# A change to a kernel

A Trainium2 kernel in raw Bass. Each change is traced through the code before it is run; then its result is given, and at the end why.

## The inputs

From the reference program:

~~~python
kernel_name = 'mk_recurrent_d2_jaxref_r8_273d60'
~~~

The reference program's inputs, by name, type and shape:

~~~text
L0_attn_x: float32 [2, 1024, 128]
L0_attn_w_qkv: float32 [128, 3072]
L0_attn_b_qkv: float32 [3072]
L0_attn_w_out: float32 [1024, 128]
L0_attn_b_out: float32 [128]
L0_ffn_router_w: float32 [128, 16]
L0_ffn_router_bias: float32 [16]
L0_ffn_expert_gate_w: float32 [15, 128, 64]
L0_ffn_expert_up_w: float32 [15, 128, 64]
L0_ffn_expert_down_w: float32 [15, 64, 128]
L0_ffn_conv_w: float32 [64, 128, 3]
L0_ffn_shared_up_w: float32 [128, 64]
L0_ffn_shared_down_w: float32 [64, 128]
L1_attn_gamma: float32 [128]
L1_attn_w_qkv: float32 [128, 3072]
L1_attn_w_out: float32 [1024, 128]
L1_ffn_w1_w: float32 [512, 128]
L1_ffn_w1_s: float32 [512]
L1_ffn_w2_w: float32 [512, 128]
L1_ffn_w2_s: float32 [512]
L1_ffn_h1_w: float32 [512, 512]
L1_ffn_h1_s: float32 [512]
L1_ffn_h2_w: float32 [512, 512]
L1_ffn_h2_s: float32 [512]
L1_ffn_w3_w: float32 [128, 512]
L1_ffn_w3_s: float32 [128]
~~~

## The kernel

This version passes the check below. Parts that the changes do not touch are left out, as marked.

~~~python
import math
from contextlib import ExitStack
import concourse.bass as bass
from concourse import mybir
F32 = mybir.dt.float32
F32R = mybir.dt.float32r
ACT = mybir.ActivationFunctionType
ALU = mybir.AluOpType
AX_X = mybir.AxisListType.X
P = 128
SEQS, LEN = 2, 1024
TOKENS = SEQS * LEN
CH = 512
CHUNKS = TOKENS // CH
HALVES = LEN // CH
HEADS, HD = 16, 64
PAIRS = HEADS // 2
STEPS = SEQS * PAIRS
KT = LEN // P
TT = CH // P
EXPERTS = 16
EPAIRS = EXPERTS // 2
HALO = 2
# ... lines 24 to 30 stand in the diff
RMS_EPS = 1e-12
SCALE = HD ** -0.5
CW = 128
LO = 32
KB = 1024
W_QK = 2 * P
W_V = W_QK + P
class Place:
    def __init__(self, nc, ctx, tag=""):
        self.nc, self.ctx, self.tag = nc, ctx, tag
    def sb(self, name, shape, dt=F32):
        return self.ctx.enter_context(self.nc.sbuf_tensor(self.tag + name, shape, dt))
    def ps(self, name, shape):
        return self.ctx.enter_context(self.nc.psum_tensor(self.tag + name, shape, F32))
    def sem(self, name):
        return self.ctx.enter_context(self.nc.semaphore(self.tag + name))
    def banks(self, *tiles):
        with ExitStack() as ctx:
            return [ctx.enter_context(self.nc.psum_tensor(n, shape, F32)) for n, shape in tiles]
class Region:
    def __init__(self, nc, start):
        self.nc, self.at = nc, -(-start // 32) * 32
    def sb(self, name, shape, dt=F32):
        t = self.nc.alloc_sbuf_tensor_at(name, shape, dt, offset=self.at)
        self.at += -(-4 * math.prod(shape[1:]) // 32) * 32
        return t
class Const:
    pass
def tile(t):
    return slice(t * P, t * P + P)
def first_norm(nc, c, a, x, xn, eps, weights_t, moe_w, sel, head_w, s_in, s_in2, s_head):
    with ExitStack() as ctx:
        at = Place(nc, ctx)
        SENT = 8
        ALL = TOKENS // P
# ... lines 66 to 70 left out
        top = at.sb("top", [P, ALL])
        sh = at.sb("sh", [P, ALL, EXPERTS])
        ex = at.sb("ex", [P, ALL, EXPERTS])
        sm = at.sb("sm", [P, ALL])
# ... lines 75 to 81 left out
        mask = at.sb("mask", [P, ALL, EXPERTS])
# ... lines 83 to 90 left out
        s_raw, s_l = at.sem("s_raw"), at.sem("s_l")
        s_fill, s_mean, s_cen, s_sq, s_var, s_sd, s_rs = (
            at.sem(n) for n in ("s_fill", "s_mean", "s_cen", "s_sq", "s_var", "s_sd", "s_rs"))
        s_spread, s_cur, s_logits, s_keep, s_lg, s_whi = (
            at.sem(n) for n in ("s_spread", "s_cur", "s_logits", "s_keep", "s_lg", "s_whi"))
        s_route, s_rex, s_turn, s_pad = (at.sem(n) for n in ("s_route", "s_rex", "s_turn", "s_pad"))
# ... lines 97 to 99 left out
        def quarter(t, i):
            size = t.shape[1] // CHUNKS
            return t[:, i * size:(i + 1) * size]
        def wide(v):
            return v[:, :].unsqueeze(2).to_broadcast([P, ALL, EXPERTS])
        with nc.Block() as block:
            @block.sync
            def _(sp):
                for i in range(2):
                    sp.dma_start(x[:, i, :], a["x"][:, i * CH:i * CH + CH]).then_inc(s_in, 16)
                sp.dma_start(c.ident[:, :], a["ident"]).then_inc(s_in, 16)
                for i in range(2, CHUNKS):
                    sp.dma_start(x[:, i, :], a["x"][:, i * CH:i * CH + CH]).then_inc(s_in2, 16)
                sp.dma_start(c.cols[:, :], a["cols"]).then_inc(s_in2, 16)
                sp.dma_start(rw[:, :], a["rw"]).then_inc(s_l, 16)
                sp.dma_start(rb[:, :, :], a["rb"].rearrange("p (t n) -> p t n", t=TT)).then_inc(s_l, 16)
# ... lines 116 to 123 stand in the diff
                pool.memset(eps[:, :], LN_EPS).then_inc(s_fill, 1)
                pool.memset(c.ones[:, :], 1.0)
                pool.memset(xn[:, 0, 0:HALO], 0.0)
                pool.memset(xn[:, HALVES, 0:HALO], 0.0)
                pool.memset(pr[:, :, EXPERTS:], -2.0)
                pool.memset(cm[:, :, EXPERTS + 1:LO], 0.0)
                pool.memset(cm[:, :, LO + EXPERTS:], 0.0)
                pool.memset(cm[:, :, EXPERTS:EXPERTS + 1], 1.0).then_inc(s_fill, 1)
                pool.wait_ge(s_raw, 16 * (len(raw) + 1))
                for i in range(CHUNKS):
                    pool.tensor_copy(quarter(sel, i), quarter(sel_raw, i))
                    for n, (hi, _) in moe_w.items():
# ... lines 136 to 143 left out
            def _(pe):
# ... lines 145 to 181 left out
            def _(act):
                act.wait_ge(s_fill, 1)
                for first in (0, 2):
                    both = (first, first + 1)
                    for i in both:
                        act.wait_ge(s_cen, i + 1)
                        act.activation(squares[i % 2][:, :], centred[i % 2][:, :], ACT.Square).then_inc(s_sq, 1)
                    for i in both:
                        act.wait_ge(s_var, i + 1)
                        act.activation(norm[i % 2][:, :], n_ps[i % 2][:, 0:TT], ACT.Sqrt, bias=eps[:, :]).then_inc(s_sd, 1)
                    for i in both:
                        act.wait_ge(s_cur, i + 1)
                        act.activation(xn[:, i, HALO:], cur[i % 2][:, :], ACT.Copy).then_inc(s_keep, 1)
                act.wait_ge(s_route, ROUTE["sh"])
                act.activation(ex[:, :, :], sh[:, :, :], ACT.Exp).then_inc(s_rex, 1)
            @block.vector
            def _(dve):
                for first in (0, 2):
# ... lines 200 to 204 left out
                    for i in both:
                        dve.wait_ge(s_sd, i + 1)
                        dve.reciprocal(inverse[i % 2][:, :], norm[i % 2][:, :]).then_inc(s_rs, 1)
# ... lines 208 to 220 left out
                dve.reduce_max(top[:, :], lg[:, :, :], AX_X).then_inc(s_route, 1)
                dve.wait_ge(s_route, ROUTE["sh0"])
                dve.tensor_tensor(sh[:, :, :], lg[:, :, :], wide(top), ALU.subtract).then_inc(s_route, 1)
                dve.wait_ge(s_rex, 1)
                dve.reduce_sum(sm[:, :], ex[:, :, :], AX_X).then_inc(s_route, 1)
                dve.wait_ge(s_route, ROUTE["sm"])
                dve.reciprocal(rsm[:, :], sm[:, :]).then_inc(s_route, 1)
                dve.wait_ge(s_route, ROUTE["rsm"])
                dve.tensor_tensor(pr[:, :, E], ex[:, :, :], wide(rsm), ALU.mult).then_inc(s_route, 1)
                dve.wait_ge(s_route, ROUTE["pr"])
                dve.sem_inc(s_pad, 1)
# ... lines 232 to 237 left out
                dve.sem_inc(s_pad, 1)
# ... lines 239 to 241 left out
                dve.reduce_sum(two[:, :], m8[:, :, 0:2], AX_X).then_inc(s_route, 1)
                dve.wait_ge(s_route, ROUTE["two"])
                dve.tensor_scalar(two_eps[:, :], two[:, :], 1e-6, None, ALU.add).then_inc(s_route, 1)
                dve.wait_ge(s_route, ROUTE["two_eps"])
                dve.reciprocal(rtwo[:, :], two_eps[:, :]).then_inc(s_route, 1)
                dve.tensor_scalar(mask[:, :, :], rep[:, :, E], 0.0, None, ALU.is_lt).then_inc(s_route, 1)
                dve.wait_ge(s_route, ROUTE["mask"])
                dve.tensor_tensor(wt[:, :, :], mask[:, :, :], pr[:, :, E], ALU.mult).then_inc(s_route, 1)
                dve.wait_ge(s_route, ROUTE["wt"])
                dve.tensor_tensor(cw[:, :, :], wt[:, :, :], wide(rtwo), ALU.mult).then_inc(s_route, 1)
                dve.wait_ge(s_route, ROUTE["cw"])
                dve.tensor_copy(cm[:, :, E].bitcast(F32R), cw[:, :, :]).then_inc(s_route, 1)
                dve.wait_ge(s_route, ROUTE["hi"])
                dve.tensor_tensor(cm[:, :, LO:LO + EXPERTS].bitcast(F32R), cw[:, :, :], cm[:, :, E], ALU.subtract)\
                   .then_inc(s_route, 1)
# ... lines 257 to 460 stand in the diff
    g_ps, u_ps, w_ps = ([t[:, :] for t in banks[2 * i:2 * i + 2]] for i in range(3))
    y_ps, n_ps = (t[:, :] for t in banks[6:])
    x_hi, x_lo = ([only.sb(f"xm_{part}{i}", [P, HALO + CH], F32R) for i in range(2)] for part in ("hi", "lo"))
    sg, su = ([only.sb(f"{n}{i}", [P, CH]) for i in range(2)] for n in ("sg", "su"))
    RING = 4
    h = [only.sb(f"h{i}", [P, CH]) for i in range(RING)]
    h_hi, h_lo = ([only.sb(f"h{i}{part}", [P, CH], F32R) for i in range(RING)] for part in ("hi", "lo"))
    gcol = keep.sb("gcol", [P, 1])
    own, gate, res, new = (keep.sb(n, [P, CH]) for n in ("own", "gate", "res", "new"))
    centred, squares, rsquares = (keep.sb(n, [P, CH]) for n in ("n1cen", "n1sq", "r1sq"))
    norm, inverse, rnorm, rclip, rinverse = (keep.sb(n, [P, TT]) for n in ("n1norm", "n1inv", "r1norm", "r1clip", "r1inv"))
    s_g, s_u, s_w, s_sg, s_su, s_h, s_hhi, s_hlo, s_y = (
        at.sem(n) for n in ("s_g", "s_u", "s_w", "s_sg", "s_su", "s_h", "s_hhi", "s_hlo", "s_y"))
    s_xhi, s_xlo, s_w8, s_own, s_sum, s_gate, s_gated, s_new = (
        at.sem(n) for n in ("s_xhi", "s_xlo", "s_w8", "s_own", "s_sum", "s_gate", "s_gated", "s_new"))
    s_mean, s_cen, s_sq, s_var, s_sd, s_rs, s_spread, s_xn = (
        at.sem(n) for n in ("s_mean", "s_cen", "s_sq", "s_var", "s_sd", "s_rs", "s_spread", "s_xn"))
    s_rsq, s_rvar, s_rsd, s_rclip, s_rrs, s_rspread, s_xr, s_xrhi, s_xrlo = (
        at.sem(n) for n in ("s_rsq", "s_rvar", "s_rsd", "s_rclip", "s_rrs", "s_rspread", "s_xr", "s_xrhi", "s_xrlo"))
    s_gcol = at.sem("s_gcol")
    ALL = CHUNKS * EPAIRS
# ... lines 482 to 519 left out
    def scalar_norm(act, kn, name):
        if name == "gate":
            act.wait_ge(s_sum, kn + 1)
# ... lines 523 to 526 left out
        elif name == "sd":
            act.wait_ge(s_var, kn + 1)
            act.activation(norm[:, :], n_ps[:, 0:TT], ACT.Sqrt, bias=eps[:, :]).then_inc(s_sd, 1)
        elif name == "rsq":
            act.wait_ge(s_xn, kn + 1)
            act.activation(rsquares[:, :], xn[:, kn, now], ACT.Square).then_inc(s_rsq, 1)
        elif name == "rsd":
            act.wait_ge(s_rvar, kn + 1)
            act.activation(rnorm[:, :], n_ps[:, 0:TT], ACT.Sqrt).then_inc(s_rsd, 1)
        elif name == "xr_hi":
            act.wait_ge(s_xr, kn + 1)
            act.activation(xr_hi[:, kn, :], xr[:, kn, :], ACT.Copy).then_inc(s_xrhi, 1)
    def vector_norm(dve, kn, name):
        if name == "sum":
            dve.wait_ge(s_y, (kn + 1) * EPAIRS)
            dve.wait_ge(s_own, kn + 1)
            dve.tensor_tensor(res[:, :], own[:, :], y_ps, ALU.add).then_inc(s_sum, 1)
        elif name == "gated":
            dve.wait_ge(s_gate, kn + 1)
            dve.scalar_tensor_tensor(out=new[:, :], in0=c.y[:, kn * CH:kn * CH + CH], scalar=c.cols[:, 0:1],
                                     in1=gate[:, :], op0=ALU.add, op1=ALU.mult).then_inc(s_gated, 1)
        elif name == "new":
            dve.wait_ge(s_gated, kn + 1)
            dve.tensor_tensor(x[:, kn, :], x[:, kn, :], new[:, :], ALU.add).then_inc(s_new, 1)
# ... lines 551 to 661 left out
    def gpsimd(pool, n):
        k, e = n // EPAIRS, n % EPAIRS
        t = n - 1
        if 0 <= t < ALL:
            r = t % RING
            if t >= RING:
                pool.wait_ge(s_y, t - RING + 1)
            pool.wait_ge(s_hhi, t + 1)
            pool.tensor_tensor(h_lo[r][:, :], h[r][:, :], h_hi[r][:, :].bitcast(F32), ALU.subtract).then_inc(s_hlo, 1)
        if e == 2 and k + 1 < CHUNKS:
            pool.wait_ge(s_xhi, k + 2)
            pool.tensor_tensor(x_lo[(k + 1) % 2][:, :], xn[:, k + 1, :], x_hi[(k + 1) % 2][:, :].bitcast(F32),
                               ALU.subtract).then_inc(s_xlo, 1)
# ... lines 675 to 677 left out
    s.s_y, s.s_sum, s.s_own, s.s_h, s.s_sg, s.s_su = s_y, s_sum, s_own, s_h, s_sg, s_su
    s.s_cen, s.s_sd, s.s_xn, s.s_rsd, s.s_xr, s.s_xrlo = s_cen, s_sd, s_xn, s_rsd, s_xr, s_xrlo
    return s
def second_attention(nc, c, e, a, xr, xr_hi, xr_lo, early, pairs, late, at):
    s = Const()
    w_raw = early.sb("w_raw", [P, PAIRS, W_V])
    wo = early.sb("wo", [P, PAIRS, P])
# ... lines 685 to 693 left out
    RING = 6
    prob = late.sb("prob", [P, RING, 2, CH])
    acc = late.sb("acc", [P, HALVES, 2, CH])
    o_sum, rden, o_n = (late.sb(n, [P, HALVES, CH]) for n in ("o_sum", "rden", "o_n"))
    st_ps, mx_ps, o_ps, pj_ps = at.banks(("st_ps", [P, 2, 2, CH]), ("mx_ps", [P, 2, CH]), ("o_ps", [P, CH]),
                                         ("pj_ps", [P, CH]))
    s_fill, s_rowfill, s_w, s_wo, s_whi, s_wlo = (
        at.sem(n) for n in ("s_fill", "s_rowfill", "s_w1", "s_wo", "s_whi1", "s_wlo"))
    s_pj, s_first = at.sem("s_pj"), at.sem("s_first")
# ... lines 703 to 705 left out
        at.sem(n) for n in ("s_hi", "s_lo", "s_v", "s_den", "s_osum", "s_rcp", "s_on", "s_out"))
# ... lines 707 to 741 left out
    def rows(h):
        return slice(HD * h, HD * h + HD)
# ... lines 744 to 778 left out
    def tensor_unit(pe, q, u):
# ... lines 780 to 789 left out
        if u[0] == "qk":
            _, t, half = u
# ... lines 792 to 840 left out
    def tensor_scores(pe, m, slot):
        half, j = slot // KT, slot % KT
        if j == 0:
            pe.wait_ge(s_max, 2 * m + half + 1)
        if m or slot >= 2:
            pe.wait_ge(s_exp, 16 * m + slot - 1)
        st = st_ps[:, slot % 2, :, :]
        qh, ql, kh, kl = (t[m % 2] for t in (q_hi, q_lo, k_hi, k_lo))
        for h in range(2):
            pe.matmul(st[:, h, :], kh[rows(h), tile(j)], qh[rows(h), half_of(half)], start=True, stop=False)
        for h in range(2):
            pe.matmul(st[:, h, :], kh[rows(h), tile(j)], ql[rows(h), half_of(half)], start=False, stop=False)
        for h in range(2):
            pe.matmul(st[:, h, :], kl[rows(h), tile(j)], qh[rows(h), half_of(half)], start=False, stop=False)
        for h in range(2):
            mm = pe.matmul(st[:, h, :], minus[rows(h), :], q_max[rows(h), half_of(half)], start=False, stop=True)
        mm.then_inc(s_st, 1)
    def tensor_outputs(pe, m, slot):
        half, j = slot // KT, slot % KT
# ... lines 860 to 890 left out
    def tensor(pe, m, b):
        first, second = maximum(m, b, 0), maximum(m, b, 1)
# ... lines 893 to 917 left out
    def scalar_unit(act, q, u):
        if u[0] == "qk":
            _, t, half = u
# ... lines 921 to 944 left out
    def scalar_begin(act):
        scalar_unit(act, 0, QK[0])
        scalar_unit(act, 0, QK[1])
        e.scalar(act, e.ALL)
        scalar_unit(act, 0, QK[2])
        scalar_unit(act, 0, QK[3])
        e.scalar_norm(act, LAST, "gate")
        act.wait_ge(e.s_y, e.ALL)
        scalar_unit(act, 0, ("v", 0))
        scalar_unit(act, 0, ("v", 1))
# ... lines 955 to 980 left out
    def vector_low(dve, q, u):
        _, t, half = u
# ... lines 983 to 986 left out
        half = u[1]
# ... lines 988 to 992 left out
        half = u[1]
# ... lines 994 to 1010 left out
    def vector_invert(dve, m, b, place):
        if (b, place) not in INVERT:
            return
        half, n, ahead = INVERT[b, place]
# ... lines 1015 to 1019 left out
        part = rden[:, half, tile(n)]
# ... lines 1021 to 1027 left out
    def vector_begin(dve):
        vector_low(dve, 0, QK[0])
        vector_low(dve, 0, QK[1])
        dve.wait_ge(s_rowfill, 2)
        vector_maxima(dve, 0, 0)
        vector_maxima(dve, 0, 1)
        vector_low(dve, 0, QK[2])
        vector_maxima(dve, 0, 2)
        vector_maxima(dve, 0, 3)
        e.vector_norm(dve, LAST, "sum")
        vector_low(dve, 0, QK[3])
        for n in range(4, 8):
            vector_maxima(dve, 0, n)
        dve.wait_ge(s_wo, 16 * (2 + PAIRS))
        vector_spread_max(dve, 0, ("tr", 0))
        vector_maxima(dve, 0, 8)
        vector_maxima(dve, 0, 9)
    def vector(dve, m, b):
        first, second = maximum(m, b, 0), maximum(m, b, 1)
# ... lines 1047 to 1070 left out
    def gpsimd(pool, m, slot):
        half, j = slot // KT, slot % KT
        if j == 0:
            return
        new, total = prob[:, (16 * m + slot) % RING, :, :], acc[:, half, :, :]
        if j == 1:
            old = prob[:, (16 * m + slot - 1) % RING, :, :]
            if m:
                pool.wait_ge(s_pj, count_of[m - 1, ("den", half)])
        else:
            old = total
            pool.wait_ge(s_acc, ADDS * m + 7 * half + j - 1)
        pool.wait_ge(s_exp, 16 * m + slot + 1)
        pool.tensor_tensor(total, old, new, ALU.add).then_inc(s_acc, 1)
    s.BATCHES = BATCHES
    s.sync, s.tensor, s.scalar, s.vector, s.gpsimd = sync, tensor, scalar, vector, gpsimd
    s.tensor_begin, s.scalar_begin, s.vector_begin = tensor_begin, scalar_begin, vector_begin
    s.vector_start, s.gpsimd_start = vector_start, gpsimd_start
    s.scalar_split, s.vector_split = scalar_split, vector_split
    s.s_pj, s.s_st, s.s_exp, s.s_mxr, s.s_pv, s.s_acc = s_pj, s_st, s_exp, s_mxr, s_pv, s_acc
# ... lines 1091 to 1094 left out
def last_network(nc, c, e, t2, a, x, xn, out, raw, at, token_places, weight_place, pair_place, raw_place, late_place):
# ... lines 1096 to 1102 left out
    RING = 3
# ... lines 1104 to 1109 left out
    BANKS = 7
    bank = at.banks(*((f"bank{i}", [P, CH]) for i in range(BANKS + 1)))
# ... lines 1112 to 1114 left out
    s_xhi, s_xlo, s_last, s_gate, s_mul, s_fin, s_store = (
        at.sem(n) for n in ("s_xhim", "s_xlom", "s_last", "s_gatem", "s_mul", "s_fin", "s_store"))
# ... lines 1117 to 1121 left out
    def use(k, layer, m, second=0):
# ... lines 1123 to 1146 left out
    def bank_free(pe, b, n):
# ... lines 1148 to 1155 left out
        k, layer, m, second = used((n - 1) * BANKS + b)
# ... lines 1157 to 1165 left out
        for second, w in ((0, "m1"), (1, "m2")):
# ... lines 1167 to 1294 left out
def experts_to_end(nc, c, a, x, xn, xr, xr_hi, xr_lo, eps, weights_t, moe_w, sel, out, XR, FIRST, HEAD):
    with ExitStack() as ctx:
        at = Place(nc, ctx)
        only = Region(nc, HEAD)
# ... lines 1299 to 1317 left out
        with nc.Block() as block:
            @block.sync
            def _(sp):
                t2.sync(sp)
                end.sync_raw(sp)
                end.sync_out(sp)
            @block.tensor
            def _(pe):
# ... lines 1326 to 1352 left out
            def _(act):
# ... lines 1354 to 1379 left out
            def _(dve):
# ... lines 1381 to 1413 left out
            def _(pool):
                t2.gpsimd_start(pool)
                for n in range(e.ALL + 1):
                    e.gpsimd(pool, n)
                for m in range(STEPS):
                    for slot in range(16):
                        t2.gpsimd(pool, m, slot)
                        if slot % 2 and split_at(m, slot // 2) is not None:
                            end.gpsimd_split(pool, split_at(m, slot // 2))
def two_layers(nc, a, out):
    with ExitStack() as ctx:
        at = Place(nc, ctx)
        c = Const()
        c.ident = at.sb("ident", [P, P])
# ... lines 1428 to 1430 left out
        c.cols = at.sb("cols", [P, 2 + 4 * HT + 1 + 1])
        x = at.sb("x", [P, CHUNKS, CH])
        xn = at.sb("xn", [P, CHUNKS, HALO + CH])
        eps = at.sb("eps", [P, 1])
        XR = nc.sbuf_base
        xr = at.sb("xr", [P, CHUNKS, CH])
        xr_hi, xr_lo = (at.sb(n, [P, CHUNKS, CH], F32R) for n in ("xr_hi", "xr_lo"))
        FIRST = nc.sbuf_base
        weights_t = at.sb("weights_t", [CW, CHUNKS, CH], F32R)
        moe_w = {n: [at.sb(f"{n}_{part}", [P, size], F32R) for part in ("hi", "lo")] for n, size in MOE_W.items()}
        sel = at.sb("sel", [CW, (EPAIRS + 1) * P], F32R)
        HEAD = nc.sbuf_base
# ... lines 1443 to 1452 stand in the diff
    import concourse.bacc as bacc
    from concourse.bass_utils import run_bass_kernel_spmd
    i = {k: np.asarray(v) for k, v in inputs.items()}
    f = np.float32
    a = {"x": i["L0_attn_x"].reshape(TOKENS, P).T}
    w = i["L0_attn_w_qkv"].reshape(P, HEADS, 3, HD)
    b = i["L0_attn_b_qkv"].reshape(HEADS, 3, HD)
    a["wq0"] = w[:, :, 0].reshape(P, -1)
    a["wkv0"] = w[:, :, 1:].reshape(P, -1)
    a["bq0"] = b[:, 0].reshape(PAIRS, P).T
    a["bkv0"] = b[:, 1:].reshape(HEADS, P).T
    a["wo0"] = i["L0_attn_w_out"].reshape(PAIRS, P, P).transpose(1, 0, 2).reshape(P, -1)
# ... lines 1465 to 1496 left out
    for e in range(EXPERTS):
        rows = [e, LO + e] if e < EXPERTS - 1 else [EXPERTS]
# ... lines 1499 to 1503 left out
    pos = np.zeros((LEN, HD), f)
# ... lines 1505 to 1507 left out
    tokens = np.arange(P) // HEADS
# ... lines 1509 to 1519 left out
~~~

## The check

Each version is built for the chip and then run in the instruction-level simulator with its race detector on. The run must end, and the outputs must be finite and agree with the reference within bounds. A version can fail by a data race, a semaphore race, a deadlock, NaN or inf, wrong values, a read of memory that it has not written, or a refusal by the build. The simulator fills memory that was never written with NaN and refuses most reads of bytes that still belong to an earlier tile.

## Change 1, to the kernel above

~~~diff
--- before.py
+++ after.py
@@ -24,7 +24,7 @@
 HID = 512
 HT = HID // P
 MOE_W = {"wg": EPAIRS * P, "wu": EPAIRS * P, "wd": EPAIRS * P, "wc": HALO * P}
-HEAD_W = {"wq0": PAIRS * P, "wkv0": HEADS * P, "wo0": PAIRS * P, "bq0": PAIRS, "bkv0": HEADS, "pos": LEN, "mask": P}
+HEAD_W = {"wo": (2, PAIRS, P), "bq": (2, PAIRS), "bk": (HEADS,), "bv": (HEADS,), "pos": (LEN,), "mask_h": (P,)}
 MLP_W = {"m1": (1, HID), "m2": (1, HID), "h1": (HT, HID), "h2": (HT, HID), "m3": (HT, P)}
 LOWEST = -3.0e38
 LN_EPS = 1e-5
@@ -116,8 +116,7 @@
                 for n, t in raw.items():
                     sp.dma_start(t[:, :], a[n]).then_inc(s_raw, 16)
                 sp.dma_start(sel_raw[:, :], a["sel"]).then_inc(s_raw, 16)
-                for n, t in head_w.items():
-                    sp.dma_start(t[:, :], a[n]).then_inc(s_head, 16)
+                load_head(sp, a, head_w, s_head)
             @block.gpsimd
             def _(pool):
                 pool.memset(c.mean[:, :], 1.0 / P)
@@ -257,204 +256,341 @@
                 for i in range(CHUNKS):
                     dve.wait_ge(s_turn, i + 1)
                     dve.tensor_copy(weights_t[:, i, :], t_ps[:, i * TT:i * TT + TT, :].rearrange("p t n -> p (t n)"))
-def head_attention(nc, c, a, xn, w, s_head):
+def load_head(sp, a, w, s_head):
+    sp.dma_start(w.wq[:, :, :], a["wq0"].rearrange("k (h n) -> k h n", n=HD)).then_inc(s_head, 16)
+    sp.dma_start(w.wkv[:, :, :], a["wkv0"].rearrange("k (h n) -> k h n", n=P)).then_inc(s_head, 16)
+    sp.dma_start(w.mask_h[:, :], a["mask"].rearrange("(t h) n -> h t n", h=HEADS)).then_inc(s_head, 16)
+    for s in range(SEQS):
+        rows = slice(HD * s, HD * s + HD)
+        sp.dma_start(w.bk[rows, :], a["bkv0"][0:HD, :]).then_inc(s_head, 16)
+        sp.dma_start(w.bv[rows, :], a["bkv0"][HD:P, :]).then_inc(s_head, 16)
+        sp.dma_start(w.pos[rows, :], a["pos"][0:HD, :]).then_inc(s_head, 16)
+        for odd in range(2):
+            of = slice(HD * odd, HD * odd + HD)
+            sp.dma_start(w.bq[rows, odd, :], a["bq0"][of, :]).then_inc(s_head, 16)
+            sp.dma_start(w.wo[rows, odd, :, :], a["wo0"][of, :].rearrange("d (p n) -> d p n", n=P)).then_inc(s_head, 16)
+HEAD_LOADS = 3 + 3 * SEQS + 4 * SEQS
+def head_attention(nc, c, xn, w, s_head, at):
+    s = Const()
     BLK = 128
-    BLOCKS = TOKENS // BLK
-    GROUPS = 4
-    G = 8
-    PER_BLOCK = BLK // (GROUPS * G)
-    TURNS = BLOCKS * PER_BLOCK
-    with ExitStack() as ctx:
-        at = Place(nc, ctx, "ha_")
-        wq, wkv, wo = (w[n][:, :].rearrange("k (h n) -> k h n", n=P) for n in ("wq0", "wkv0", "wo0"))
-        bq, bkv, mask, pos = w["bq0"], w["bkv0"], w["mask"], w["pos"]
-        q = [at.sb(f"q{i}", [P, BLK * HEADS]) for i in range(2)]
-        kv = [at.sb(f"kv{i}", [P, BLK * HEADS]) for i in range(2)]
-        masked = [at.sb(f"masked{i}", [P, GROUPS, P]) for i in range(2)]
-        top = [at.sb(f"top{i}", [P, GROUPS]) for i in range(2)]
-        shift = [at.sb(f"shift{i}", [P, GROUPS]) for i in range(2)]
-        total = [at.sb(f"total{i}", [P, GROUPS]) for i in range(4)]
-        rtotal = [at.sb(f"rtotal{i}", [P, GROUPS]) for i in range(4)]
-        ex = [at.sb(f"ex{i}", [P, GROUPS, P]) for i in range(4)]
-        prob = [at.sb(f"prob{i}", [P, GROUPS, P]) for i in range(4)]
-        prob_t = [at.sb(f"prob_t{i}", [P, GROUPS, P]) for i in range(2)]
-        v_t = [at.sb(f"v_t{i}", [P, GROUPS, HD]) for i in range(4)]
-        o = [at.sb(f"o{i}", [P, PAIRS, BLK]) for i in range(2)]
-        pj_ps = [at.ps(f"pj_ps{i}", [P, 4, BLK]) for i in range(2)]
-        s_ps = [at.ps(f"s_ps{i}", [P, GROUPS, P]) for i in range(2)]
-        v_ps, p_ps = at.ps("v_ps", [P, GROUPS, P]), at.ps("p_ps", [P, GROUPS, P])
-        o_ps, y_ps = at.ps("o_ps", [P, GROUPS, G * PAIRS]), at.ps("y_ps", [P, BLK])
-        s_pj, s_pjout = at.sem("s_pj"), at.sem("s_pjout")
-        s_score, s_vturn, s_top, s_shift, s_ex, s_vt = (
-            at.sem(n) for n in ("s_score", "s_vturn", "s_top", "s_shift", "s_ex", "s_vt"))
-        s_rt, s_norm, s_pturn, s_pt, s_o, s_oc = (at.sem(n) for n in ("s_rt", "s_norm", "s_pturn", "s_pt", "s_o", "s_oc"))
-        s_y, s_yc = at.sem("s_y"), at.sem("s_yc")
-        s_zero, s_pad = at.sem("s_zero"), at.sem("s_pad")
-        UNITS = 6
-        UNIT_AT = {0: (0, 1), 1: (2, 3), 2: (4, 5)}
-        def x_of(b):
-            return xn[:, b // TT, HALO + (b % TT) * BLK:HALO + (b % TT + 1) * BLK]
-        def pos_of(b):
-            return pos[:, (b % (LEN // BLK)) * BLK:(b % (LEN // BLK) + 1) * BLK]
-        def group(n, g):
-            t = n % PER_BLOCK
-            return tile(t * GROUPS + g)
-        def units(n):
-            b = n // PER_BLOCK + 1
-            return [(b, u) for u in UNIT_AT.get(n % PER_BLOCK, ())] if b < BLOCKS else []
-        with nc.Block() as block:
-            @block.tensor
-            def _(pe):
-                def project(b, u):
-                    n = b * UNITS + u
-                    if n >= 2:
-                        pe.wait_ge(s_pjout, n - 1)
-                    for j in range(4):
-                        lhs = wq[:, 4 * u + j, :] if u < 2 else wkv[:, 4 * (u - 2) + j, :]
-                        mm = pe.matmul(pj_ps[n % 2][:, j, :], lhs, x_of(b), start=True, stop=True)
-                    mm.then_inc(s_pj, 1)
-                pe.wait_ge(s_head, 16 * len(w))
-                for u in range(UNITS):
-                    project(0, u)
-                for n in range(TURNS + 4):
-                    b = n // PER_BLOCK
-                    if n < TURNS:
-                        if n % PER_BLOCK == 0:
-                            if n == 0:
-                                pe.wait_ge(s_zero, 1)
-                            pe.wait_ge(s_pjout, (b + 1) * UNITS)
-                        if n >= 2:
-                            pe.wait_ge(s_top, n - 1)
-                        for g in range(GROUPS):
-                            mm = pe.matmul(s_ps[n % 2][:, g, :], q[b % 2][:, group(n, g)], kv[b % 2][:, group(n, g)],
-                                           start=True, stop=True)
-                        mm.then_inc(s_score, 1)
-                        if n >= 1:
-                            pe.wait_ge(s_vt, n)
-                        for g in range(GROUPS):
-                            mm = pe.transpose(v_ps[:, g, :], kv[b % 2][:, group(n, g)], c.ident[:, :])
-                        mm.then_inc(s_vturn, 1)
-                    for b_next, u in units(n):
-                        project(b_next, u)
-                    t = n - 2
-                    if 0 <= t < TURNS:
-                        pe.wait_ge(s_norm, t + 1)
-                        if t >= 1:
-                            pe.wait_ge(s_pt, t)
-                        for g in range(GROUPS):
-                            mm = pe.transpose(p_ps[:, g, :], prob[t % 4][:, g, :], c.ident[:, :])
-                        mm.then_inc(s_pturn, 1)
-                    t = n - 3
-                    if 0 <= t < TURNS:
-                        pe.wait_ge(s_vt, t + 1)
-                        pe.wait_ge(s_pt, t + 1)
-                        if t >= 1:
-                            pe.wait_ge(s_oc, t)
-                        for g in range(GROUPS):
-                            for odd in range(2):
-                                mm = pe.matmul(o_ps[HD * odd:HD * odd + HD, g, :], v_t[t % 4][:, g, :],
-                                               prob_t[t % 2][:, g, odd:P:2], start=True, stop=True, skip_group_check=True)
-                        mm.then_inc(s_o, 1)
-                    if n % PER_BLOCK == PER_BLOCK - 1 and n >= PER_BLOCK:
-                        b = n // PER_BLOCK - 1
-                        pe.wait_ge(s_oc, (b + 1) * PER_BLOCK)
-                        if b >= 1:
-                            pe.wait_ge(s_yc, b)
-                        for p in range(PAIRS):
-                            mm = pe.matmul(y_ps[:, :], wo[:, p, :], o[b % 2][:, p, :], start=p == 0, stop=p == PAIRS - 1)
-                        mm.then_inc(s_y, 1)
-            @block.vector
-            def _(dve):
-                def project(b, u):
-                    n = b * UNITS + u
-                    if u == 0 and b >= 2:
-                        dve.wait_ge(s_score, (b - 1) * PER_BLOCK)
-                        dve.wait_ge(s_vturn, (b - 1) * PER_BLOCK)
-                    dve.wait_ge(s_pj, n + 1)
-                    if u < 2:
-                        q_out = q[b % 2][0:HD, :].rearrange("r (t h) -> r h t", h=HEADS)
-                        for odd in range(2):
-                            rows = slice(HD * odd, HD * odd + HD)
-                            d = dve.tensor_tensor(q_out[:, 8 * u + odd:8 * u + 8:2, :], pj_ps[n % 2][rows, :, :],
-                                                  bq[rows, 4 * u:4 * u + 4].unsqueeze(2).to_broadcast([HD, 4, BLK]),
-                                                  ALU.add)
-                    else:
-                        kv_out = kv[b % 2][:, :].rearrange("r (t h) -> r h t", h=HEADS)
-                        for j in range(4):
-                            h = 4 * (u - 2) + j
-                            d = dve.scalar_tensor_tensor(out=kv_out[:, h, :], in0=pj_ps[n % 2][:, j, :],
-                                                         scalar=bkv[:, h:h + 1], in1=pos_of(b), op0=ALU.add, op1=ALU.add)
-                    d.then_inc(s_pjout, 1)
-                for i in range(2):
-                    d = dve.memset(q[i][HD:P, :], 0.0)
-                d.then_inc(s_zero, 1)
-                dve.wait_ge(s_head, 16 * len(w))
-                for u in range(UNITS):
-                    project(0, u)
-                for n in range(TURNS + 4):
-                    if n < TURNS:
-                        if n >= 2:
-                            dve.wait_ge(s_ex, n - 1)
-                        dve.wait_ge(s_score, n + 1)
-                        dve.sem_inc(s_pad, 1)
-                        for g in range(GROUPS):
-                            d = dve.tensor_tensor_reduce(masked[n % 2][:, g, :], s_ps[n % 2][:, g, :], mask[:, :], 1.0,
-                                                         LOWEST, ALU.add, ALU.max, top[n % 2][:, g:g + 1])
-                        d.then_inc(s_top, 1)
-                        dve.wait_ge(s_top, n + 1)
-                        dve.tensor_scalar(shift[n % 2][:, :], top[n % 2][:, :], -SCALE, None, ALU.mult).then_inc(s_shift, 1)
-                    for b_next, u in units(n):
-                        project(b_next, u)
-                    t = n - 1
-                    if 0 <= t < TURNS:
-                        if t >= 4:
-                            dve.wait_ge(s_norm, t - 3)
-                        dve.wait_ge(s_ex, t + 1)
-                        dve.reciprocal(rtotal[t % 4][:, :], total[t % 4][:, :]).then_inc(s_rt, 1)
-                    t = n - 3
-                    if 0 <= t < TURNS:
-                        b, part = t // PER_BLOCK, t % PER_BLOCK
-                        if part == 0 and b >= 2:
-                            dve.wait_ge(s_y, b - 1)
-                        dve.wait_ge(s_o, t + 1)
-                        tokens = slice(part * GROUPS * G, (part + 1) * GROUPS * G)
-                        dve.tensor_copy(o[b % 2][:, :, tokens].rearrange("r p t -> r t p"),
-                                        o_ps[:, :, :].rearrange("r g (t p) -> r (g t) p", p=PAIRS)).then_inc(s_oc, 1)
-            @block.scalar
-            def _(act):
-                for n in range(TURNS + 4):
-                    if n < TURNS:
-                        if n >= 4:
-                            act.wait_ge(s_norm, n - 3)
-                        act.wait_ge(s_shift, n + 1)
-                        for g in range(GROUPS):
-                            d = act.activation(ex[n % 4][:, g, :], masked[n % 2][:, g, :], ACT.Exp,
-                                               bias=shift[n % 2][:, g:g + 1], scale=SCALE,
-                                               accum_out=total[n % 4][:, g:g + 1])
-                        d.then_inc(s_ex, 1)
-                        if n >= 4:
-                            act.wait_ge(s_o, n - 3)
-                        act.wait_ge(s_vturn, n + 1)
-                        act.activation(v_t[n % 4][:, :, :], v_ps[:, :, HD:P], ACT.Copy).then_inc(s_vt, 1)
-                    t = n - 2
-                    if 0 <= t < TURNS:
-                        if t >= 2:
-                            act.wait_ge(s_o, t - 1)
-                        act.wait_ge(s_pturn, t + 1)
-                        act.activation(prob_t[t % 2][:, :, :], p_ps[:, :, :], ACT.Copy).then_inc(s_pt, 1)
-                    if n % PER_BLOCK == PER_BLOCK - 1 and n >= PER_BLOCK:
-                        b = n // PER_BLOCK - 1
-                        act.wait_ge(s_y, b + 1)
-                        act.activation(c.y[:, b * BLK:b * BLK + BLK], y_ps[:, :], ACT.Copy).then_inc(s_yc, 1)
-            @block.gpsimd
-            def _(pool):
-                for t in range(TURNS):
-                    if t >= 4:
-                        pool.wait_ge(s_pturn, t - 3)
-                    pool.wait_ge(s_rt, t + 1)
-                    pool.tensor_tensor(prob[t % 4][:, :, :], ex[t % 4][:, :, :],
-                                       rtotal[t % 4][:, :].unsqueeze(2).to_broadcast([P, GROUPS, P]), ALU.mult)\
-                        .then_inc(s_norm, 1)
+    BLOCKS = LEN // BLK
+    GROUPS, G = 8, 8
+    TURN = GROUPS * G
+    TURNS = LEN // TURN
+    UNIT = 4
+    QU = HEADS // UNIT
+    UNITS = 3 * QU
+    s.TURNS = TURNS
+    q, k = ([at.sb(f"{n}{i}", [P, HEADS, BLK]) for i in range(2)] for n in ("q", "k"))
+    v = [at.sb(f"v{i}", [P, BLK // TURN, G, HEADS, GROUPS]) for i in range(2)]
+    kb = at.sb("kb", [P, HEADS, BLK])
+    same = at.sb("same", [P, HEADS, G])
+    own = at.sb("own", [P, GROUPS])
+    sm = [at.sb(f"sm{i}", [P, SEQS * GROUPS // 2, HEADS, G]) for i in range(2)]
+    sc, ex, prob = ([at.sb(f"{n}{i}", [P, SEQS, HEADS, GROUPS]) for i in range(2)] for n in ("sc", "ex", "prob"))
+    top, total, rtotal = ([at.sb(f"{n}{i}", [P, SEQS, GROUPS]) for i in range(2)] for n in ("top", "total", "rtotal"))
+    pt = [at.sb(f"pt{i}", [P, SEQS, HEADS, G]) for i in range(2)]
+    wide0 = at.sb("wide0", [P, SEQS, G // 2, HEADS, GROUPS])
+    wide1 = [at.sb(f"wide1{i}", [P, SEQS, G // 2, HEADS, GROUPS]) for i in range(2)]
+    vt = [at.sb(f"vt{i}", [P, G, P]) for i in range(3)]
+    o = at.sb("o", [P, G, HEADS, GROUPS])
+    s_ps = at.ps("s_ps", [P, SEQS, CH])
+    x_ps = [at.ps(f"x_ps{i}", [P, G // 2, P]) for i in range(2)]
+    o_ps = [at.ps(f"o_ps{i}", [P, G // 2, P]) for i in range(2)]
+    pj_ps = [at.ps(f"pj_ps{i}", [P, UNIT, BLK]) for i in range(2)]
+    p_ps = x_ps[0][:, 0:SEQS, :]
+    y_ps = [t[:, 0, 0:TURN] for t in o_ps]
+    s_mask = at.sem("s_mask")
+    s_pj, s_qk, s_vo, s_kb = (at.sem(n) for n in ("s_pj", "s_qk", "s_vo", "s_kb"))
+    s_score, s_mul, s_red, s_vt, s_vtc, s_wide, s_o, s_oc = (
+        at.sem(n) for n in ("s_score", "s_mul", "s_red", "s_vt", "s_vtc", "s_wide", "s_o", "s_oc"))
+    s_top, s_sub, s_ex, s_sum, s_rec, s_prob, s_pt, s_ptc, s_y, s_yc = (
+        at.sem(n) for n in ("s_top", "s_sub", "s_ex", "s_sum", "s_rec", "s_prob", "s_pt", "s_ptc", "s_y", "s_yc"))
+    def rows(seq):
+        return slice(HD * seq, HD * seq + HD)
+    def group(t, i, g):
+        return t.rearrange("r h n -> r (h n)")[:, i % 2 * GROUPS + g::2 * GROUPS]
+    def by_group(t):
+        return t[:, :, :, :].rearrange("r s h g -> r s g h")
+    def over_heads(t):
+        return t[:, :, :].unsqueeze(2).to_broadcast([P, SEQS, HEADS, GROUPS])
+    def units(i, of):
+        b = i // 2 + 1
+        return [(b, i % 2 * UNITS // 2 + u) for u in of] if i < TURNS and b < BLOCKS else []
+    def wide_of(n, r):
+        return wide1[n % 2] if r else wide0
+    def tensor_project(pe, b, u):
+        n = b * UNITS + u
+        if n >= 2:
+            b_was, u_was = divmod(n - 2, UNITS)
+            if u_was < 2 * QU:
+                pe.wait_ge(s_qk, b_was * 2 * QU + u_was + 1)
+            else:
+                pe.wait_ge(s_vo, b_was * QU + u_was - 2 * QU + 1)
+        for j in range(UNIT):
+            h = u % QU * UNIT + j
+            if u < QU:
+                lhs = w.wq[:, h % PAIRS * 2 + h // PAIRS, :]
+            elif u < 2 * QU:
+                lhs = w.wkv[:, h, 0:HD]
+            else:
+                lhs = w.wkv[:, h, HD:P]
+            for seq in range(SEQS):
+                at_token = HALO + b % TT * BLK
+                mm = pe.matmul(pj_ps[n % 2][rows(seq), j, :], lhs,
+                               xn[:, seq * HALVES + b // TT, at_token:at_token + BLK],
+                               start=True, stop=True, skip_group_check=True)
+        mm.then_inc(s_pj, 1)
+    def tensor_scores(pe, i, half):
+        if half == 0 and i % 2 == 0:
+            pe.wait_ge(s_qk, (i // 2 + 1) * 2 * QU)
+        if 2 * i + half >= 1:
+            pe.wait_ge(s_mul, 2 * i + half)
+        for g in range(GROUPS // 2):
+            for seq in range(SEQS):
+                mm = pe.matmul(s_ps[:, seq, tile(g)],
+                               group(q[i // 2 % 2][rows(seq)], i, half * GROUPS // 2 + g),
+                               group(k[i // 2 % 2][rows(seq)], i, half * GROUPS // 2 + g),
+                               start=True, stop=True)
+        mm.then_inc(s_score, 1)
+    def tensor_values(pe, i, half):
+        if half == 0 and i % 2 == 0:
+            pe.wait_ge(s_vo, (i // 2 + 1) * QU)
+        if half == 0 and i >= 2:
+            pe.wait_ge(s_ptc, i - 1)
+        if half == 1 and i >= 1:
+            pe.wait_ge(s_vtc, 2 * i)
+        for t in range(G // 2):
+            mm = pe.transpose(x_ps[half][:, t, :], v[i // 2 % 2][:, i % 2, half * G // 2 + t, :, :], c.ident[:, :])
+        mm.then_inc(s_vt, 1)
+    def tensor_turn(pe, n):
+        pe.wait_ge(s_prob, n + 1)
+        pe.wait_ge(s_vtc, 2 * min(n + 1, TURNS - 1) + 1)
+        for seq in range(SEQS):
+            mm = pe.transpose(p_ps[:, seq, :], prob[n % 2][:, seq, :, :], c.ident[:, :])
+        mm.then_inc(s_pt, 1)
+    def tensor_out(pe, n, r):
+        pe.wait_ge(s_vtc, 2 * n + r + 1)
+        pe.wait_ge(s_wide, 2 * n + r + 1)
+        if n >= 1:
+            pe.wait_ge(s_yc, n)
+        for t in range(G // 2):
+            for seq in range(SEQS):
+                mm = pe.matmul(o_ps[r][rows(seq), t, :], vt[n % 3][:, r * G // 2 + t, rows(seq)],
+                               wide_of(n, r)[:, seq, t, :, :], start=True, stop=True, skip_group_check=True)
+        mm.then_inc(s_o, 1)
+    def tensor_y(pe, n):
+        pe.wait_ge(s_oc, 2 * n + 2)
+        for h in range(HEADS):
+            for seq in range(SEQS):
+                mm = pe.matmul(y_ps[seq], w.wo[rows(seq), h // PAIRS, h % PAIRS, :], o[rows(seq), :, h, :],
+                               start=h == 0, stop=h == HEADS - 1, skip_group_check=True)
+        mm.then_inc(s_y, 1)
+    def tensor_begin(pe):
+        pe.wait_ge(s_head, 16 * HEAD_LOADS)
+        for u in range(UNITS):
+            tensor_project(pe, 0, u)
+    def tensor(pe, i):
+        if i < TURNS:
+            tensor_scores(pe, i, 0)
+        for b, u in units(i, (0, 1)):
+            tensor_project(pe, b, u)
+        if 0 <= i - 3:
+            tensor_out(pe, i - 3, 1)
+        for b, u in units(i, (2,)):
+            tensor_project(pe, b, u)
+        if i < TURNS:
+            tensor_values(pe, i, 0)
+            tensor_scores(pe, i, 1)
+        if 0 <= i - 3:
+            tensor_y(pe, i - 3)
+        for b, u in units(i, (3, 4)):
+            tensor_project(pe, b, u)
+        if 0 <= i - 2 < TURNS:
+            tensor_out(pe, i - 2, 0)
+        for b, u in units(i, (5,)):
+            tensor_project(pe, b, u)
+        if 0 <= i - 1 < TURNS:
+            tensor_turn(pe, i - 1)
+        if i < TURNS:
+            tensor_values(pe, i, 1)
+    def vector_project(dve, b, u):
+        n = b * UNITS + u
+        if u >= 2 * QU:
+            return
+        if u == 0 and b >= 2:
+            dve.wait_ge(s_score, 4 * (b - 1))
+        heads = slice(u % QU * UNIT, u % QU * UNIT + UNIT)
+        if u < QU:
+            dve.wait_ge(s_pj, n + 1)
+            bias = w.bq[:, :, :].rearrange("r o p -> r (o p)")[:, heads].unsqueeze(2).to_broadcast([P, UNIT, BLK])
+            d = dve.tensor_tensor(q[b % 2][:, heads, :], pj_ps[n % 2][:, :, :], bias, ALU.add)
+        else:
+            dve.wait_ge(s_kb, b * QU + u - QU + 1)
+            dve.wait_ge(s_pj, n + 1)
+            d = dve.tensor_tensor(k[b % 2][:, heads, :], pj_ps[n % 2][:, :, :], kb[:, heads, :], ALU.add)
+        d.then_inc(s_qk, 1)
+    def vector_same(dve, i, half):
+        dve.wait_ge(s_score, 2 * i + half + 1)
+        dve.tensor_tensor(sm[half][:, :, :, :], s_ps[:, :, :].rearrange("r s (g h t) -> r (s g) h t", g=GROUPS // 2, t=G),
+                          same[:, :, :].unsqueeze(1).to_broadcast([P, SEQS * GROUPS // 2, HEADS, G]), ALU.mult)\
+           .then_inc(s_mul, 1)
+    def vector_reduce(dve, i, half):
+        dve.wait_ge(s_mul, 2 * i + half + 1)
+        if i >= 2:
+            dve.wait_ge(s_sub, i - 1)
+        of = slice(half * GROUPS // 2, half * GROUPS // 2 + GROUPS // 2)
+        dve.reduce_sum(by_group(sc[i % 2])[:, :, of, :],
+                       sm[half][:, :, :, :].rearrange("r (s g) h t -> r s g h t", s=SEQS), AX_X).then_inc(s_red, 1)
+    def vector_begin(dve):
+        dve.wait_ge(s_head, 16 * HEAD_LOADS)
+        dve.tensor_scalar(same[:, :, :], w.mask_h[:, :].rearrange("r (t h) -> r h t", h=HEADS), 0.0, None, ALU.is_ge)
+        dve.tensor_scalar(own[:, :], w.mask_h[:, 0:P:HEADS], 0.0, None, ALU.is_ge).then_inc(s_mask, 1)
+        for u in range(UNITS):
+            vector_project(dve, 0, u)
+        dve.wait_ge(s_mask, 1)
+    def vector(dve, i):
+        if i < TURNS:
+            vector_same(dve, i, 0)
+        for b, u in units(i, (0,)):
+            vector_project(dve, b, u)
+        n = i - 1
+        if 0 <= n < TURNS:
+            dve.wait_ge(s_ex, n + 1)
+            dve.reduce_sum(total[n % 2][:, :, :], by_group(ex[n % 2]), AX_X).then_inc(s_sum, 1)
+        if i < TURNS:
+            vector_reduce(dve, i, 0)
+        if 0 <= n < TURNS:
+            dve.wait_ge(s_sum, n + 1)
+            dve.reciprocal(rtotal[n % 2][:, :, :], total[n % 2][:, :, :]).then_inc(s_rec, 1)
+        for b, u in units(i, (1, 2)):
+            vector_project(dve, b, u)
+        if i < TURNS:
+            vector_same(dve, i, 1)
+        for b, u in units(i, (3,)):
+            vector_project(dve, b, u)
+        if i < TURNS:
+            vector_reduce(dve, i, 1)
+        for b, u in units(i, (4,)):
+            vector_project(dve, b, u)
+        if i < TURNS:
+            dve.wait_ge(s_red, 2 * i + 2)
+            dve.reduce_max(top[i % 2][:, :, :], by_group(sc[i % 2]), AX_X).then_inc(s_top, 1)
+        for b, u in units(i, (5,)):
+            vector_project(dve, b, u)
+    def scalar_project(act, b, u):
+        n = b * UNITS + u
+        if u < 2 * QU:
+            return
+        if u == 2 * QU and b >= 2:
+            act.wait_ge(s_vt, 4 * (b - 1))
+        act.wait_ge(s_pj, n + 1)
+        for j in range(UNIT):
+            h = u % QU * UNIT + j
+            d = act.activation(v[b % 2][:, :, :, h, :].rearrange("r o t g -> r t o g"),
+                               pj_ps[n % 2][:, j, :].rearrange("r (t o g) -> r t o g", t=G, g=GROUPS),
+                               ACT.Identity, bias=w.bv[:, h:h + 1])
+        d.then_inc(s_vo, 1)
+    def scalar_out(act, n, r):
+        if r == 0 and n >= 1:
+            act.wait_ge(s_y, n)
+        act.wait_ge(s_o, 2 * n + r + 1)
+        act.activation(o[:, r * G // 2:r * G // 2 + G // 2, :, :], o_ps[r][:, :, :].rearrange("r t (h g) -> r t h g", g=GROUPS),
+                       ACT.Copy).then_inc(s_oc, 1)
+    def scalar_values(act, i, half):
+        if i >= 3:
+            act.wait_ge(s_o, 2 * (i - 3) + half + 1)
+        act.wait_ge(s_vt, 2 * i + half + 1)
+        act.activation(vt[i % 3][:, half * G // 2:half * G // 2 + G // 2, :], x_ps[half][:, :, :], ACT.Copy)\
+           .then_inc(s_vtc, 1)
+    def scalar_begin(act):
+        act.wait_ge(s_head, 16 * HEAD_LOADS)
+        for u in range(UNITS):
+            scalar_project(act, 0, u)
+    def scalar(act, i):
+        n = i - 1
+        if 0 <= n < TURNS:
+            act.wait_ge(s_sub, n + 1)
+            act.activation(ex[n % 2][:, :, :, :], ex[n % 2][:, :, :, :], ACT.Exp, scale=SCALE).then_inc(s_ex, 1)
+        for b, u in units(i, (0, 1)):
+            scalar_project(act, b, u)
+        if 0 <= i - 3:
+            scalar_out(act, i - 3, 1)
+        for b, u in units(i, (2,)):
+            scalar_project(act, b, u)
+        if i < TURNS:
+            scalar_values(act, i, 0)
+        if 0 <= i - 3:
+            n = i - 3
+            act.wait_ge(s_y, n + 1)
+            tokens = c.y[:, :].rearrange("r (s b t o g) -> r s b t o g", s=SEQS, t=G, g=GROUPS, o=BLK // TURN)
+            for seq in range(SEQS):
+                d = act.activation(tokens[:, seq, n // 2, :, n % 2, :], y_ps[seq].rearrange("r (t g) -> r t g", t=G),
+                                   ACT.Copy)
+            d.then_inc(s_yc, 1)
+        for b, u in units(i, (3, 4)):
+            scalar_project(act, b, u)
+        if 0 <= i - 2 < TURNS:
+            scalar_out(act, i - 2, 0)
+        for b, u in units(i, (5,)):
+            scalar_project(act, b, u)
+        n = i - 1
+        if 0 <= n < TURNS:
+            if n >= 2:
+                act.wait_ge(s_wide, 2 * (n - 1))
+            act.wait_ge(s_pt, n + 1)
+            act.activation(pt[n % 2][:, :, :, :].rearrange("r s h t -> r s (h t)"), p_ps[:, :, :], ACT.Copy)\
+               .then_inc(s_ptc, 1)
+        if i < TURNS:
+            scalar_values(act, i, 1)
+    def gpsimd_keys(pool, b, j):
+        if b >= 1:
+            pool.wait_ge(s_qk, (b - 1) * 2 * QU + QU + j + 1)
+        heads = slice(j * UNIT, j * UNIT + UNIT)
+        pool.tensor_tensor(kb[:, heads, :], w.pos[:, b * BLK:b * BLK + BLK].unsqueeze(1).to_broadcast([P, UNIT, BLK]),
+                           w.bk[:, heads].unsqueeze(2).to_broadcast([P, UNIT, BLK]), ALU.add).then_inc(s_kb, 1)
+    def gpsimd_wide(pool, n, r):
+        pool.wait_ge(s_ptc, n + 1)
+        if n >= 2 - (r == 0):
+            pool.wait_ge(s_o, 2 * (n - 1) + 1 if r == 0 else 2 * (n - 2) + 2)
+        for seq in range(SEQS):
+            t = pt[n % 2][:, seq, :, r * G // 2:r * G // 2 + G // 2].rearrange("r h t -> r t h")
+            d = pool.tensor_tensor(wide_of(n, r)[:, seq, :, :, :].rearrange("r t h g -> r t h g"),
+                                   t.unsqueeze(3).to_broadcast([P, G // 2, HEADS, GROUPS]),
+                                   own[:, :].unsqueeze(1).unsqueeze(1).to_broadcast([P, G // 2, HEADS, GROUPS]), ALU.mult)
+        d.then_inc(s_wide, 1)
+    def gpsimd_begin(pool):
+        pool.wait_ge(s_head, 16 * HEAD_LOADS)
+        for j in range(QU):
+            gpsimd_keys(pool, 0, j)
+        for j in range(2):
+            gpsimd_keys(pool, 1, j)
+        pool.wait_ge(s_mask, 1)
+    def gpsimd(pool, i):
+        n = i - 1
+        if 0 <= n < TURNS:
+            pool.wait_ge(s_top, n + 1)
+            pool.tensor_tensor(ex[n % 2][:, :, :, :], sc[n % 2][:, :, :, :], over_heads(top[n % 2]), ALU.subtract)\
+                .then_inc(s_sub, 1)
+        if 0 <= i - 2 < TURNS:
+            gpsimd_wide(pool, i - 2, 0)
+        if 0 <= n < TURNS:
+            if n >= 2:
+                pool.wait_ge(s_pt, n - 1)
+            pool.wait_ge(s_rec, n + 1)
+            pool.tensor_tensor(prob[n % 2][:, :, :, :], ex[n % 2][:, :, :, :], over_heads(rtotal[n % 2]), ALU.mult)\
+                .then_inc(s_prob, 1)
+        if 0 <= i - 2 < TURNS:
+            gpsimd_wide(pool, i - 2, 1)
+        b = i // 2 + 1 + i % 2
+        if i < TURNS and b < BLOCKS:
+            for j in ((0, 1) if i % 2 else (2, 3)):
+                gpsimd_keys(pool, b, j)
+    s.tensor_begin, s.tensor = tensor_begin, tensor
+    s.vector_begin, s.vector = vector_begin, vector
+    s.scalar_begin, s.scalar = scalar_begin, scalar
+    s.gpsimd_begin, s.gpsimd = gpsimd_begin, gpsimd
+    return s
 def experts(nc, c, x, xn, xr, xr_hi, xr_lo, eps, weights_t, moe_w, sel, at, only, keep):
     s = Const()
     banks = at.banks(*((n, [P, CH]) for n in ("g_ps0", "g_ps1", "u_ps0", "u_ps1", "w_ps0", "w_ps1", "y_ps", "n_ps")))
@@ -1443,10 +1579,36 @@
         s_in, s_in2 = at.sem("s_in"), at.sem("s_in2")
         with ExitStack() as first:
             one = Place(nc, first)
-            head_w = {n: one.sb("head_" + n, [P, size]) for n, size in HEAD_W.items()}
+            room = Region(nc, XR)
+            head_w = Const()
+            head_w.wq, head_w.wkv = room.sb("head_wq", [P, HEADS, HD]), room.sb("head_wkv", [P, HEADS, P])
+            head_w.wo, head_w.bq, head_w.bk, head_w.bv, head_w.pos, head_w.mask_h = (
+                one.sb("head_" + n, [P, *size]) for n, size in HEAD_W.items())
             s_head = one.sem("s_head")
             first_norm(nc, c, a, x, xn, eps, weights_t, moe_w, sel, head_w, s_in, s_in2, s_head)
-            head_attention(nc, c, a, xn, head_w, s_head)
+            with ExitStack() as second:
+                head = head_attention(nc, c, xn, head_w, s_head, Place(nc, second, "ha_"))
+                with nc.Block() as block:
+                    @block.tensor
+                    def _(pe):
+                        head.tensor_begin(pe)
+                        for i in range(head.TURNS + 3):
+                            head.tensor(pe, i)
+                    @block.scalar
+                    def _(act):
+                        head.scalar_begin(act)
+                        for i in range(head.TURNS + 3):
+                            head.scalar(act, i)
+                    @block.vector
+                    def _(dve):
+                        head.vector_begin(dve)
+                        for i in range(head.TURNS + 3):
+                            head.vector(dve, i)
+                    @block.gpsimd
+                    def _(pool):
+                        head.gpsimd_begin(pool)
+                        for i in range(head.TURNS + 3):
+                            head.gpsimd(pool, i)
         experts_to_end(nc, c, a, x, xn, xr, xr_hi, xr_lo, eps, weights_t, moe_w, sel, out, XR, FIRST, HEAD)
 def kernel(**inputs):
     import numpy as np
~~~

### Trace

1. The hunks, in order.
- `HEAD_W`: becomes shapes for `wo, bq, bk, bv, pos, mask_h`.
- Sync block of `first_norm`: `load_head` replaces the loop and increments `s_head`.
- `head_attention`: rewritten. PSUM is `s_ps`, `x_ps`, `o_ps`, `pj_ps`; `p_ps` aliases `x_ps[0]` and `y_ps` aliases both `o_ps`. Buffers and semaphores are new, with per-engine functions per turn.
- `two_layers`: `head_wq` and `head_wkv` go at `XR`; one Block runs `TURNS + 3` trips.

2. Do the loads add up? There are 3 for `wq, wkv, mask_h`, then per sequence 3 plus 2×2. That is 3 + 6 + 8 = 17, which equals `HEAD_LOADS`. Every consumer of weights waits `16 * HEAD_LOADS` = 272, the full total. The mask source is [16, 8, 128] against a [128, 128] destination, equal in element count and row order; whether the builder insists on equal ranks is not printed.

3. Does the `XR` region collide? `wq` is 16·64·4 = 4096 bytes and `wkv` 16·128·4 = 8192, together 12288. `xr`, `xr_hi`, `xr_lo` cover 24576. Nothing printed writes `xr` before `experts_to_end`, so these bytes are free.

4. Space and banks. The new attention tiles come to about 101 KiB and the head weights to about 13 KiB. Allocations in left-out lines prevent an exact total. PSUM: `s_ps` [P, 2, 512] is two banks, and `x_ps`, `o_ps`, `pj_ps` are two each, so eight exactly.

5. Is the arithmetic the same? A token in a block is t·16 + o·8 + g. `group` starts at `i % 2 * GROUPS + g` and steps 16 over 2048 columns, giving 128 columns ordered (h, t). `same` keeps the column with equal t, and the sum over t leaves `sc[(h t), s, h', g]`. After the transpose, partitions are (h', g), and `vt`, made from `v[.., t, h, g]`, has the same order. `own` selects g. The q head permutation `h % PAIRS * 2 + h // PAIRS` agrees with `bq` (o p) and `wo[.., h // PAIRS, h % PAIRS]`. The values agree.

6. Do row tiles share a bank? In `tensor_scores`, seq 0 uses rows 0–63 and bank 0 of `s_ps`, seq 1 rows 64–127 and bank 1. In `tensor_y` the two accumulations are in `y_ps[0]` and `y_ps[1]`, different banks. `tensor_out` and `tensor_project` put column tiles in one bank with full K, which the Trainium skill's PSUM page permits for column tiles. Their outputs are single-matmul groups, so clearing bits loses no sum.

7. `o_ps` with `y_ps`. `tensor_y(n)` waits `s_oc` 2n + 2, so both halves are copied out. `tensor_out(n, r)` waits `s_yc` n, so the previous y was read. `o` is rewritten only after `s_y` n. At n = 0 nothing precedes, and n = 15 is served at i = 18.

8. `x_ps[0]` with `p_ps`, a middle trip. At i = 5, `tensor_values(5, 0)` waits `s_ptc` 4, so turns 0 to 3 were copied. `tensor_turn(4)` waits `s_vtc` 2·5 + 1 = 11, which is the copy of values (5, 0). `x_ps[1]` waits `s_vtc` 2i. These hold.

9. The first trips of `x_ps[0]`. At i = 0, `tensor_values(0, 0)` writes it; the ACT copy `vt[0] <- x_ps[0]` is `s_vtc` increment 1. `tensor_turn(-1)` is skipped. At i = 1, `tensor_values(1, 0)` writes `x_ps[0]` again. Its guards are `half == 0 and i % 2 == 0` (false), `half == 0 and i >= 2` (false) and `half == 1` (false), so it has no wait of its own. Does an earlier PE wait imply `s_vtc >= 1`?

10. The PE waits before that point, beside `s_head`, `s_qk` 1 to 8 and `s_vo` 1 and 2 in `tensor_begin`:
- `tensor_scores(0, 0)`: `s_qk` 8.
- Block 1, u = 0 and 1: n − 2 = 10 and 11, so `s_vo` 3 and 4. Both come from `scalar_begin`, before any `scalar_values`.
- u = 2 to 5: `s_qk` 9 to 12.
- `tensor_values(0, 0)`: `s_vo` 4.
- `tensor_scores(0, 1)`: `s_mul` 1; `tensor_scores(1, 0)`: `s_mul` 2.
- u = 6, 7, 8 in trip 1: `s_qk` 13, 14, 15.
- `tensor_values(0, 1)`: no wait.
So only `s_mul` and `s_qk` can carry the order.

11. Does DVE learn of the ACT copy first? `s_qk` 15 is `vector_project(1, 6)`, run in `vector(1)` right after `vector_same(1, 0)` and before `dve.wait_ge(s_ex, n + 1)`. Its waits are `s_kb` 4 + 6 − 4 + 1 = 7 and `s_pj`. Earlier DVE waits are `s_head`, `s_pj`, `s_kb`, `s_score`, `s_mul`, `s_red` and `s_mask`, none from ACT. `s_kb` 7 is `gpsimd_keys(1, 2)` in `gpsimd(0)`, which waits only `s_qk` 7; earlier Pool waits are `s_head`, `s_qk` and `s_mask`.

12. Hence nothing orders the ACT read of `x_ps[0]` in `scalar_values(0, 0)` with the PE write in `tensor_values(1, 0)`. `tensor_turn(0)` waits `s_vtc` 3 and `tensor_values(1, 1)` waits `s_vtc` 2, both issued after the write. The engines are independent, and the PSUM page says a TensorE write with a ScalarE read in one bank and quadrant is a collision. In usual timing the copy is long finished, but no semaphore says so.

13. The other rings, briefly.
- `ex`: Pool `subtract` n follows Pool's wait `s_ptc` n − 1 in `gpsimd_wide(n - 2, 0)`, after `s_pt` n − 1 and `s_prob` n − 1, the increment of Pool `mult` n − 2, which waited `s_rec`, after the DVE sum.
- `sc` and `top`: covered by `s_sub` i − 1.
- `rtotal`: covered through `s_ex`, `s_sub` and Pool order.
- `prob`: `s_pt` n − 1. `pt`: `s_wide` 2(n − 1).
- `wide0`: `s_o` 2(n − 1) + 1. `wide1`: `s_o` 2(n − 2) + 2.
- `vt`, three slots: `s_o` 2(i − 3) + half + 1.
- `q` and `k`: `s_score` 4(b − 1). `v`: `s_vt` 4(b − 1).
- `kb`: `s_qk`.
Each closes.

14. Deadlock: in trip 1, ACT waits `s_sub` 1, from `s_top` 1, from `vector(0)`, which needs PE only through `tensor_scores(0, 1)`. PE at `tensor_turn(0)` needs `s_prob` 1, reached after exp, sum, reciprocal and Pool `mult`. No cycle appears.

15. Ranking: the build-side doubts are weak and the values agree. The one fault found is the unguarded second write of `x_ps[0]` at i = 1, an ordering gap on every schedule even where the timing is kind. The forecast is that the race detector reports it as a data race between PE and ACT.

Verdict before the run: it fails with a data race (chance of passing: 13 in 100).

### Result

The version failed with a data race.

~~~text
PsumBankConflict: PSUM bank conflict (core 0): PE WRITE(ha_x_ps0) and the earlier Activation READ(ha_x_ps0) both use PSUM bank 2, partitions 0-31, and nothing orders them: the earlier instruction is Activation instruction #30 and engine PE is only synchronized with Activation instructions through #29.
Prior Instruction I-2678 : ACT Activation wait:S[ha_s_vt]>=1 out=[dt.float32@ha_vt0_set:[[1024, 128], [1, 512]]] in=[dt.float32@ha_x_ps0_set:[[512, 128], [1, 512]], 0, 1, 0] func=ActivationFunctionType.Copy  update:S[ha_s_vtc]++1
Current Instruction I-613 :  PE Matmult out=[dt.float32@ha_x_ps0_set:[[512, 128], [1, 128]]] in=[dt.float32@ident_set:[[128, 128], [1, 128]], dt.float32@ha_v0_set+1024:[[2048, 128], [1, 128]]] start_tensor_calc=True stop_tensor_calc=True is_transpose=True tile_size=(128, 128) tile_position=(0, 0) 
~~~

## Trying a fix

Step 9 found this fault. `I-2678` is `scalar_values(0, 0)` reading `ha_x_ps0`; `I-613`, with `ha_v0_set+1024`, is the first transpose of `tensor_values(1, 0)`. PE is synchronized only through #29, short of Activation #30. The write must wait for that copy's `s_vtc` increment.

~~~diff
--- before.py
+++ after.py
@@ -357,4 +357,6 @@
         if half == 0 and i % 2 == 0:
             pe.wait_ge(s_vo, (i // 2 + 1) * QU)
+        if half == 0 and i >= 1:
+            pe.wait_ge(s_vtc, 2 * i - 1)
         if half == 0 and i >= 2:
             pe.wait_ge(s_ptc, i - 1)
~~~

For half 0, `2 * i - 1` counts the copy of values (i - 1, 0), so the wait at i = 1 is for 1. That copy runs in `scalar(i - 1)` and needs nothing from PE trip i, so no cycle arises. From i = 2 the `s_ptc` wait already implies it. Half 1 and the last `tensor_turn` are ordered, the latter through `s_wide`. The remaining risk is a later fault hidden by this stop, or a value error. Chance of passing: 84 in 100.

The patched version passed the check.

The pass confirms that the missing order at i = 1 was the only thing stopping the check; the patched version was not run on a chip. It cures the fault, giving up only the overlap of that write with ACT's first copy. From i = 2 the wait is redundant, and no other printed place needs it. "Step 9 found this fault" is inexact: step 9 asks the question, and step 12 concludes.

## Why change 1 failed

The rule, from the PSUM page: accesses by two engines to one bank and quadrant need an order between them. Before the change `v_ps` had it from its second turn: `if n >= 1` with `pe.wait_ge(s_vt, n)`.

On a chip nothing forbids the overlap; the PSUM page gives collision errors and wrong reads, and a late copy would also read the next turn's values. How often the timing would allow it was not run.

The trace in hindsight. Steps 9 to 12 decided it: the missing guard at i = 1, and the walk showing that neither `s_mul` nor `s_qk` 15 carries the completion of that ACT copy. Recounted, `s_vo` 3 and 4, `s_qk` 9 to 15, `s_kb` 7 and `s_vtc` 3 all hold.

Step 14 is false in "which needs PE only through `tensor_scores(0, 1)`": before `s_top` 1, `vector(0)` also runs `vector_project(1, 4)`, which waits `s_pj` 17 from PE. That projection precedes `tensor_turn(0)` in PE order, so no cycle follows.

Step 4 left the space total open because of left-out lines, and step 2 left the mask load's ranks open. The patched version, which differs from the failing one only in the added guard, settles both, along with the deadlock and value questions.

To carry over. When a reused buffer in a pipeline borrows a wait from a later stage, check its rewrites in the first trips separately: that wait does not exist until the stage has started.
